# A change to a kernel

A Trainium2 kernel in raw Bass. Each change is traced through the code before it is run; then its result is given, and at the end why.

## The inputs

From the reference program:

~~~python
kernel_name = 'mk_hybrid_d1_jaxref_r4_7a97df'
~~~

The reference program's inputs, by name, type and shape:

~~~text
L0_attn_a_x: float32 [8, 512, 256]
L0_attn_a_c_attn_w: float32 [768, 256]
L0_attn_a_c_attn_b: float32 [768]
L0_attn_a_q2l_w: float32 [32, 16]
L0_attn_a_q2l_b: float32 [32]
L0_attn_a_kv2l_w: float32 [32, 16]
L0_attn_a_kv2l_b: float32 [32]
L0_attn_a_l2o_w: float32 [16, 32]
L0_attn_a_l2o_b: float32 [16]
L0_attn_a_wqk_w: float32 [32, 32]
L0_attn_a_wqk_b: float32 [32]
L0_attn_a_cproj_w: float32 [256, 256]
L0_attn_a_cproj_b: float32 [256]
L0_attn_b_gamma: float32 [256]
L0_attn_b_beta: float32 [256]
L0_attn_b_in_w: float32 [256, 1024]
L0_attn_b_conv_w: float32 [512, 4]
L0_attn_b_conv_b: float32 [512]
L0_attn_b_xproj_w: float32 [512, 96]
L0_attn_b_dt_w: float32 [64, 512]
L0_attn_b_dt_b: float32 [512]
L0_attn_b_A_log: float32 [512, 16]
L0_attn_b_D_skip: float32 [512]
L0_attn_b_conv_w_b: float32 [512, 4]
L0_attn_b_conv_b_b: float32 [512]
L0_attn_b_xproj_w_b: float32 [512, 96]
L0_attn_b_dt_w_b: float32 [64, 512]
L0_attn_b_dt_b_b: float32 [512]
L0_attn_b_A_log_b: float32 [512, 16]
L0_attn_b_D_skip_b: float32 [512]
L0_attn_b_merge_w: float32 [1024, 512]
L0_attn_b_out_w: float32 [512, 256]
L0_ffn_w_gate: float32 [704, 256]
L0_ffn_w_up: float32 [704, 256]
L0_ffn_w_down: float32 [256, 704]
~~~

## The kernel

This version passes the check below. Parts that the changes do not touch are left out, as marked.

~~~python
from contextlib import ExitStack
from itertools import chain
import numpy as np
import concourse.bass as bass
from concourse import mybir
from concourse.alu_op_type import AluOpType as ALU
ACT = mybir.ActivationFunctionType
AX = mybir.AxisListType
F32 = mybir.dt.float32
BF16 = mybir.dt.bfloat16
I32 = mybir.dt.int32
P = 128
B, T, C = 8, 512, 256
TT = T // P
CK = C // P
H, HD, L = 16, 16, 32
HL = H * L
MT = HL // P
F = 704
FT = (F + P - 1) // P
FR = F - (FT - 1) * P
FH = F // 2
BLK = 16
DI, DS, DC, DR = 512, 16, 4, 64
DT = DI // P
PAD = DC - 1
TP = T + 2 * PAD
XD = DR + 2 * DS
EPS = 1e-5
NP, NQ = 2 * DT, DS // 2
NU = NP * NQ
NK = B * NU
NG = B * NP
SLOTS, BS, CS = 4, 2, 3
ADDED, SHARED = range(21, 43), ()
YB = 2
SB = (3, 4, 5, 6, 7)
SCALE = float(L) ** -0.5
NEG = -1e30
MAGIC = 1.5 * 2.0 ** 22
EXPONENT = 0x7F800000
LEAST, MOST = -1e-22, 1e25
TIE = 1.0 + 2.0 ** -22
EXP_SET = "natural_log_exp_and_others"
class Steps:
    def __init__(self, sem, known):
        self.sem, self.known = sem, known
        self.n = 0
        self.names = {}
    def mark(self, *name):
        self.n += 1
        if name:
            self.names[name] = self.n
        return 1
    def at(self, *name):
        return self.known.get(name, 1)
    def table(self):
        return self.names
HEADS = [(r, m) for a in range(2) for m in range(MT) for r in (2 * a, 2 * a + 1)]
def attention_steps():
    order, at, ready_t, ready_p = [], {}, {}, {}
    def place():
        for t in sorted(ready_t):
            if len(order) >= ready_t[t]:
                ready_p[t] = len(order) + 4
                del ready_t[t]
                order.append(("T", t, 0, 0))
                return True
        for t in sorted(ready_p):
            if len(order) >= ready_p[t]:
                del ready_p[t]
                order.append(("P", t, 0, 0))
                return True
        return False
    for t in range(TT):
        n = T // ((t + 1) * P)
        for o in range(0, H, n):
            while o % 2 == 0 and place():
                pass
            at[t, o + n - 1] = len(order)
            order.append(("S", t, o, n))
        ready_t[t] = len(order) + 7
    while ready_t or ready_p:
        if not place():
            order.append(("N", 0, 0, 0))
    return order, at
STEPS, HEAD_AT = attention_steps()
NS = len(STEPS)
LAST = [HEAD_AT[t, H - 1] for t in range(TT)]
RING = {i: n for n, i in enumerate(i for i in range(NS) if STEPS[i][0] == "S")}
BY_RING = {n: i for i, n in RING.items()}
def before(i, kinds, stride):
    i -= stride
    while i >= 0 and STEPS[i][0] not in kinds:
        i -= stride
    return i
def earlier(i, n):
    return BY_RING.get(RING[i] - n, -1)
def mixed_with(i):
    kind, t, o, n = STEPS[i]
    return i if n > 1 or o % 2 else i + 1
MERGE_N, FFN_N, LAT_N, ATT_N, PREP_N = 18, 53, 26, NS + 3, 32
PREP_EARLY = 25
VISITS = {
    "merge": (1, 5, 4, 0, 1, 0, 1, 0, 1, 5),
    "ffn2": (2, 4, 0, 6, 0, 11, 2, 6, 3, 4, 3, 4, 3, 5),
    "lat": (1, 2, 2, 2, 1, 0, 3, 2, 4, 2, 0, 2, 0, 5, 0),
    "att": (0, 2, 2, 1, 1, 1, 2, 1, 0, 3, 1, 0, 2, 1, 4, 4, 1, 0, 0, 2, 1, 1,
            0, 3, 0, 2, 0, 4, 1, 1, 2, 1, 3, 1, 0, 4, 1, 2, 3, 0, 1, 3, 0, 0, 3),
    "ffn1": (5, 2, 7, 9, 2, 5, 3, 4, 2, 6, 5, 3),
    "early": (2, 3, 4, 0, 1, 1, 0, 0, 6, 0, 2, 6),
    "late": (1, 0, 0, 0, 0, 0, 0, 1, 1, 0, 4, 0, 0, 0, 0),
}
def pace(b):
    stages = ["merge"]
    if b >= 1:
        stages += ["ffn2"]
    if b + 1 < B:
        stages += ["lat", "att", "ffn1", "early", "late"]
    out = [n for s in stages for n in VISITS[s]]
    assert len(out) <= 2 * NU, len(out)
    return out + [0] * (2 * NU - len(out))
def advance(side, visits):
    for _ in range(visits):
        next(side)
def drain(side):
    for _ in side:
        pass
def hybrid_block(nc, known, d, out):
    with ExitStack() as ctx:
        def sb(name, shape, dt=F32):
            return ctx.enter_context(nc.sbuf_tensor("sb_" + name, shape, dt))
        def sem(name):
            return ctx.enter_context(nc.semaphore(name))
        def scratch(name, shape):
            return nc.dram_tensor(name, shape, F32, kind="Internal").ap()
        ident = sb("ident", [P, P])
        identb = sb("identb", [P, P], BF16)
        maskb = sb("maskb", [P, P], BF16)
        cos, sin = sb("cos", [P, T]), sb("sin", [P, T])
        ones = sb("ones", [L + 1, P])
        zerob = sb("zerob", [P, P], BF16)
        e16 = sb("e16", [1, 17])
        w_lat = [[sb(f"w_lat{w}{r}", [P, CK, HL]) for r in range(2)] for w in range(2)]
        b_lat = sb("b_lat", [P, 2 * 2 * MT])
        w_qk = sb("w_qk", [P, P])
        b_qk = sb("b_qk", [P, 1])
        w_v = sb("w_v", [P, CK, C])
        biases = sb("biases", [L + 1, C])
        b_v, b_proj = biases[0:1], biases[L:L + 1]
        w_proj = sb("w_proj", [P, MT, C])
        w_gu = sb("w_gu", [P, CK, 2 * F])
        w_down = sb("w_down", [P, FT, C])
        w_in = sb("w_in", [P, CK, 2 * DI])
        w_conv = sb("w_conv", [P, 2, DT, DC])
        b_conv = sb("b_conv", [P, 2, DT])
        w_x = sb("w_x", [P, 2, DT, XD])
        w_dt = sb("w_dt", [DR, 2, DI])
        b_dt = sb("b_dt", [P, 2, DT])
        neg_a = sb("neg_a", [P, 2, DT, DS])
        d_skip = sb("d_skip", [P, 2, DT])
        w_merge = sb("w_merge", [P, 2 * DT, DI])
        w_out = sb("w_out", [P, DT, C])
        gamma, beta = sb("gamma", [P, CK]), sb("beta", [P, CK])
        x, xin = sb("x", [P, TT, C]), sb("xin", [P, TT, C])
        stats = sb("stats", [P, 2, TT, 6])
        moment = sb("moment", [P, 2, 5, TT])
        mean, var, ve = sb("mean", [P, 2, TT]), sb("var", [P, 2, TT]), sb("ve", [P, 2, TT])
        rstd, rstd3, ve3 = sb("rstd", [P, 2, TT]), sb("rstd3", [P, TT]), sb("ve3", [P, TT])
        own_rows = sb("own_rows", [P, 4])
        minus_half, minus_one = sb("minus_half", [P, TT]), sb("minus_one", [P, 1])
        nmax, esum, einv = sb("nmax", [P, TT * H]), sb("esum", [P, TT * H]), sb("einv", [P, TT * H])
        NB, XB = F // BLK, 2 * C // BLK
        q_amax, q_s, q_r = sb("q_amax", [P, NB]), sb("q_s", [P, NB]), sb("q_r", [P, NB])
        qx_amax, qx_s, qx_r = sb("qx_amax", [P, 2, XB]), sb("qx_s", [P, 2, XB]), sb("qx_r", [P, 2, XB])
        ARENA = 29200
        arena = sb("arena", [P, ARENA])
        place = [0]
        def area(*shape, start=None, rows=P):
            if start is not None:
                place[0] = start
            n = int(np.prod(shape))
            a = place[0]
            place[0] += n
            assert place[0] <= ARENA, place[0]
            v = arena[0:rows, a:a + n]
            if len(shape) == 2:
                v = v.rearrange("p (a b) -> p a b", b=shape[1])
            if len(shape) == 3:
                v = v.rearrange("p (a b c) -> p a b c", b=shape[1], c=shape[2])
            return v
        ycat = area(2 * DT, T, start=0)
        soft = area(4, T)
        zt = soft[:, 3]
        dt, u, xcr = area(2, T), area(2, T), area(2, T)
        rows_b, rows_c = [area(2, T) for _ in range(BS)], [area(2, T) for _ in range(CS)]
        dBu = [area(2, T) for _ in range(SLOTS)]
        at_xT = place[0]
        xT, xh, xq = area(CK, T), area(TT, C), area(TT, C)
        W = place[0]
        lat = [area(MT, T, start=W), area(MT, T)]
        val = area(TT * C + HD)
        at_cs = place[0]
        cs, sn = area(2, T), area(2, T)
        pr, prT = area(2, T, start=at_cs), area(3, T)
        yT, einv_wide = area(T, start=at_xT), area(T)
        qz = area(MT, 4, P)
        qnx = [area(2 * C, start=W), area(2 * C)]
        sg, hh, qn, qm = area(F), area(F), area(F), area(F)
        qmx = sg[:, 0:2 * C]
        hq = area(2, F)
        hqT = area(2, FT, P)
        xs = area(DT, TP, start=W)
        xc = [area(DT, T), arena[:, at_xT + CK * T:W].rearrange("p (a b) -> p a b", b=T)]
        xds = [area(T, rows=XD), area(T, rows=XD)]
        zs = area(DT, T)
        zraw = zs
        yg = arena[:, W:W + DT * T].rearrange("p (a b) -> p a b", b=T)
        qn_w, qm_w = [area(F, start=0), area(F)], [area(F), area(F)]
        wat = area(3 * H, C, rows=HD)
        rows_gu = area(2 * F * CK)
        rows_d = area(CK * F)
        qk17, bq17 = area(2, 2 * L, rows=17), area(3 * H, rows=17)
        kv2l_a, l2oT, mt17 = area(17, rows=L), area(HD, rows=L), area(HD, rows=17)
        lob = area(HD, rows=1)
        a_log = area(2, DT * DS)
        psum = ctx.enter_context(nc.psum_tensor("banks", [P, 8, T], F32))
        rows_bc = scratch("rows_bc", (B, 2, 2 * DS, T))
        kept_x = scratch("kept_x", (B, P, TT, C))
        kept_zs = scratch("kept_zs", (B, P, DT, T))
        kept_xc = scratch("kept_xc", (B, 2, P, DT, T))
        kept_z = scratch("kept_z", (B, 2, P, DT, T))
        s_w, s_xin, s_out = sem("weights_loaded"), sem("x_loaded"), sem("out_stored")
        s_rows = [sem("b_c_rows_stored_0"), sem("b_c_rows_stored_1")]
        s_kept_x, s_kept_zs = sem("residual_stored"), sem("gate_stored")
        s_kept_xc = [sem("xc_stored_0"), sem("xc_stored_1")]
        s_kept_z = [sem("dt_input_stored_0"), sem("dt_input_stored_1")]
        s_x, s_yg = sem("residual_loaded"), sem("gate_loaded")
        s_zt = sem("dt_input_loaded")
        s_xcr = [sem("xc_loaded_0"), sem("xc_loaded_1")]
        s_b = [sem(f"b_spread_{i}") for i in range(BS)]
        s_c = [sem(f"c_spread_{i}") for i in range(CS)]
        V = Steps(sem("vector_steps"), known.get("V", {}))
        A = Steps(sem("scalar_steps"), known.get("A", {}))
        E = Steps(sem("tensor_steps"), known.get("E", {}))
        G = Steps(sem("gpsimd_steps"), known.get("G", {}))
        def col(ap, n):
            return ap.rearrange("(a p) -> p a", p=n)
        loads = [
            (ident[:, :], d["c_ident"]), (identb[:, :], d["c_identb"]), (maskb[:, :], d["c_mask"]),
            (cos[:, :], d["c_cos"]), (sin[:, :], d["c_sin"]),
            (ones[0:1, :], d["c_ones"]), (ones[L:L + 1, :], d["c_ones"]), (e16[:, :], d["c_e16"]),
            (wat, d["c_attn_w"].rearrange("(s j) c -> j s c", j=HD)),
            (bq17[0:HD], d["c_attn_b"].rearrange("(s j) -> j s", j=HD)),
            (bq17[HD:HD + 1], d["c_ones"][:, 0:3 * H]),
            (kv2l_a[:, 0:HD], d["kv2l_w"]), (kv2l_a[:, HD:HD + 1], d["kv2l_b"].rearrange("(a b) -> a b", b=1)),
            (l2oT, d["l2o_w"].rearrange("o l -> l o")),
            (lob, d["l2o_b"].rearrange("(a b) -> a b", a=1)),
            (b_proj, d["cproj_b"].rearrange("(a b) -> a b", a=1)),
            (w_in[:, :, :], d["in_w"].rearrange("(a p) n -> p a n", p=P)),
            (w_merge[:, :, :], d["merge_w"].rearrange("(a p) n -> p a n", p=P)),
            (w_out[:, :, :], d["out_w"].rearrange("(a p) n -> p a n", p=P)),
            (gamma[:, :], col(d["gamma"], P)), (beta[:, :], col(d["beta"], P)),
        ]
        for w, name in enumerate(("q2l", "kv2l")):
            loads += [(qk17[0:HD, w, 0:L], d[name + "_w"].rearrange("l j -> j l")),
                      (qk17[HD:HD + 1, w, 0:L], d[name + "_b"].rearrange("(a b) -> a b", b=1))]
        for r in range(4):
            loads += [(w_qk[L * r:L * r + L, L * r:L * r + L], d["wqk_w"].rearrange("m l -> l m")),
                      (b_qk[L * r:L * r + L, :], d["wqk_b"].rearrange("(a b) -> a b", b=1))]
            loads += [(w_proj[L * r:L * r + HD], d["cproj_t"].rearrange("(g j o) c -> j o g c", j=4, o=HD)[r])]
        rg = rows_gu.rearrange("p (a b) -> p a b", b=C)
        full = FT - 1
        loads += [
            (rg[:, 0:full], d["w_gate"][0:full * P].rearrange("(a p) c -> p a c", p=P)),
            (rg[0:FR, full], d["w_gate"][full * P:F]),
            (rg[FR:P, full], d["w_up"][0:P - FR]),
            (rg[:, FT:2 * full + 1], d["w_up"][P - FR:F].rearrange("(a p) c -> p a c", p=P)),
            (rows_d.rearrange("p (a b) -> p a b", b=F), d["w_down"].rearrange("(a p) f -> p a f", p=P)),
        ]
        for s, e in enumerate(("", "_b")):
            loads += [
                (w_conv[:, s], d["conv_w" + e].rearrange("(a p) k -> p a k", p=P)),
                (b_conv[:, s], col(d["conv_b" + e], P)),
                (w_x[:, s], d["xproj_w" + e].rearrange("(a p) n -> p a n", p=P)),
                (w_dt[:, s], d["dt_w" + e]),
                (b_dt[:, s], col(d["dt_b" + e], P)),
                (a_log[:, s].rearrange("p (a n) -> p a n", n=DS), d["A_log" + e].rearrange("(a p) n -> p a n", p=P)),
                (d_skip[:, s], col(d["D_skip" + e], P)),
            ]
        LOADED = 16 * len(loads)
        def by_block(ap):
            return ap.rearrange("p (a e) -> p a e", e=BLK)
        def by_scale(scales, n):
            return scales[:, 0:n // BLK].unsqueeze(2).to_broadcast([P, n // BLK, BLK])
        def weight_rows(i):
            return rows_gu[:, i * F:i * F + F] if i < 2 * CK else rows_d[:, (i - 2 * CK) * F:(i - 2 * CK) * F + F]
        def pair(tiles, which):
            return tiles[:, 2 * which:2 * which + 2].rearrange("p a b -> p (a b)")
        x_dram = d["x"].rearrange("b (t p) c -> b p t c", p=P)
        out_dram = out.rearrange("b (t p) c -> b p t c", p=P)
        def unit(K):
            b, k = divmod(K, NU)
            p, q = divmod(k, NQ)
            return b, p, q, p // DT, p % DT
        def added(K):
            return K % NU in ADDED
        def shared(K):
            return K % NU in SHARED
        def tile_at(t):
            return 9 + 8 * t
        def lat_banks(j):
            return (SB[0], SB[1]) if j in (0, 2, 4, 5, 6) else (SB[2], SB[3])
        LAT_AT = (4, 6, 8, 10, 12, 15, 18, 20)
        def prep_bank(m):
            return SB[(2 + m) % 4]
        def dt_bank(m):
            return (SB[0], SB[1], SB[3], SB[2])[m]
        block = ctx.enter_context(nc.Block())
        def idle(n):
            for _ in range(n):
                yield
        @block.sync
        def _(sp):
            sp.wait_ge(V.sem, V.at("cleared"))
            for dst, src in loads:
                sp.dma_start(dst, src, allow_slow_non_contiguous=True).then_inc(s_w, 16)
            def merge(c, n):
                latest = min((c + 2 if n is None else n) - 1, B - 1)
                for v in range(MERGE_N):
                    if v == 0:
                        if c == B - 1:
                            store_out(c - 1)
                            sp.wait_ge(s_out, 16 * c)
                        if latest >= 0:
                            done = 16 * (latest + 1)
                            sp.wait_ge(s_kept_x, done)
                            sp.wait_ge(s_kept_zs, done)
                            for s in range(2):
                                sp.wait_ge(s_kept_xc[s], done)
                                sp.wait_ge(s_kept_z[s], done)
                                sp.wait_ge(s_rows[s], done)
                        if n is not None:
                            if n >= 1:
                                sp.wait_ge(V.sem, V.at("attended", n - 1, TT - 1))
                            sp.dma_start(xin[:, :, :], x_dram[n]).then_inc(s_xin, 16)
                        if c is not None:
                            sp.dma_start(yg, kept_zs[c]).then_inc(s_yg, 16)
                            sp.dma_start(x[:, :, :], kept_x[c]).then_inc(s_x, 16)
                    yield
            def store_out(c):
                sp.wait_ge(V.sem, V.at("ffn_out", c, 1, TT - 1))
                sp.dma_start(out_dram[c], x[:, :, :]).then_inc(s_out, 16)
            def latents(n):
                for v in range(LAT_N):
                    if v == 3 and n >= 2:
                        store_out(n - 2)
                    yield
            def prep(n):
                for v in range(PREP_N):
                    if v == 6:
                        sp.wait_ge(G.sem, G.at("residual", n))
                        sp.dma_start(kept_x[n], x[:, :, :]).then_inc(s_kept_x, 16)
                    if v == 17:
                        sp.wait_ge(A.sem, A.at("z", n, DT - 1))
                        sp.dma_start(kept_zs[n], zs).then_inc(s_kept_zs, 16)
                    for s, first in ((0, 19), (1, 25)):
                        if v == first:
                            sp.wait_ge(A.sem, A.at("xc", n, s, DT - 1))
                            sp.dma_start(kept_xc[n, s], xc[s]).then_inc(s_kept_xc[s], 16)
                        if v == first + 2:
                            sp.wait_ge(A.sem, A.at("xds", n, s))
                            sp.dma_start(rows_bc[n, s], xds[s][DR:XD]).then_inc(s_rows[s], 16)
                        if v == first + 5:
                            sp.wait_ge(A.sem, A.at("zraw", n, s, DT - 1))
                            sp.dma_start(kept_z[n, s], zraw).then_inc(s_kept_z[s], 16)
                    yield
            def beside(c, n):
                yield from merge(c, n)
                if c is not None:
                    yield from idle(FFN_N)
                if n is not None:
                    yield from latents(n)
                    yield from idle(ATT_N + FFN_N)
                    yield from prep(n)
            def load_z(g):
                b, p = divmod(g, NP)
                s, m = divmod(p, DT)
                if g >= 1:
                    sp.wait_ge(G.sem, G.at("soft_sum", g - 1))
                sp.wait_ge(s_kept_z[s], 16 * (b + 1))
                sp.dma_start(zt, kept_z[b, s, :, m]).then_inc(s_zt, 16)
            def load_xc(g):
                b, p = divmod(g, NP)
                s, m = divmod(p, DT)
                if g >= 2:
                    sp.wait_ge(V.sem, V.at("ycat", g - 2))
                sp.wait_ge(s_kept_xc[s], 16 * (b + 1))
                sp.dma_start(xcr[:, g % 2], kept_xc[b, s, :, m]).then_inc(s_xcr[g % 2], 16)
            def spread_b(K):
                b, p, q, s, m = unit(K)
                if m == 0 and q == 0:
                    sp.wait_ge(s_rows[s], 16 * (b + 1))
                if K >= BS:
                    sp.wait_ge(G.sem, G.at("dBu", K - BS))
                rows = rows_bc[b, s, 2 * q:2 * q + 2]
                sp.dma_start(rows_b[K % BS], rows.unsqueeze(0).to_broadcast([P, 2, T])).then_inc(s_b[K % BS], 16)
            def spread_c(K):
                b, p, q, s, m = unit(K)
                if m == 0 and q == 0:
                    sp.wait_ge(s_rows[s], 16 * (b + 1))
                if K >= CS and shared(K - CS):
                    sp.wait_ge(G.sem, G.at("hc", K - CS))
                elif K >= CS:
                    sp.wait_ge(V.sem, V.at("hc", K - CS, 1))
                rows = rows_bc[b, s, DS + 2 * q:DS + 2 * q + 2]
                sp.dma_start(rows_c[K % CS], rows.unsqueeze(0).to_broadcast([P, 2, T])).then_inc(s_c[K % CS], 16)
            drain(beside(None, 0))
            load_z(0)
            load_xc(0)
            for K in range(BS):
                spread_b(K)
            for K in range(CS):
                spread_c(K)
            for K in range(BS, BS + 2):
                spread_b(K)
            load_z(1)
            for b in range(B):
                visits = pace(b)
                side = beside(b - 1 if b >= 1 else None, b + 1 if b + 1 < B else None)
                for k in range(NU):
                    K = b * NU + k
                    g, q = divmod(K, NQ)
                    advance(side, visits[2 * k])
                    if K + BS + 2 < NK:
                        spread_b(K + BS + 2)
                    if K + CS < NK:
                        spread_c(K + CS)
                    if q == 0 and g + 1 < NG:
                        load_xc(g + 1)
                    if q == NQ - 2 and g + 2 < NG:
                        load_z(g + 2)
                    advance(side, visits[2 * k + 1])
            drain(beside(B - 1, None))
            store_out(B - 1)
            sp.wait_ge(s_out, 16 * B)
        @block.vector
        def _(v):
            def after(n):
                v.wait_ge(V.sem, n)
            def amax(src, dst, *name):
                v.tensor_reduce(dst, by_block(src), AX.X, ALU.max, apply_absolute_value=True).then_inc(V.sem, V.mark())
            def scales(amax_, s):
                after(V.n)
                v.tensor_scalar(s, amax_, 1.0 / 6.0, 1e-12, ALU.mult, ALU.max).then_inc(V.sem, V.mark())
                after(V.n)
                v.tensor_scalar(amax_, s, TIE, None, ALU.mult).then_inc(V.sem, V.mark())
            def inverse(amax_, r):
                after(V.n)
                v.reciprocal(r, amax_).then_inc(V.sem, V.mark())
            def scaled(src, r, qn_, n):
                after(V.n)
                v.tensor_tensor(by_block(qn_), by_block(src), by_scale(r, n), ALU.mult).then_inc(V.sem, V.mark())
            def exponents(qn_, qm_):
                after(V.n)
                v.tensor_scalar(qm_.bitcast(I32), qn_.bitcast(I32), EXPONENT, None, ALU.bitwise_and
                                ).then_inc(V.sem, V.mark())
            def magic(qm_):
                after(V.n)
                v.tensor_scalar(qm_, qm_, 1.0, MAGIC, ALU.max, ALU.mult).then_inc(V.sem, V.mark())
            def add_magic(qn_, qm_):
                after(V.n)
                v.tensor_tensor(qn_, qn_, qm_, ALU.add).then_inc(V.sem, V.mark())
            def grid(qn_, qm_, *name):
                after(V.n)
                v.tensor_tensor(qn_, qn_, qm_, ALU.subtract).then_inc(V.sem, V.mark("grid", *name))
            def tile_stats(w, src, t):
                v.bn_stats(stats[:, w, t], src).then_inc(V.sem, V.mark())
            def moments(w):
                after(V.n)
                v.tensor_tensor(moment[:, w, 0], stats[:, w, :, 1], stats[:, w, :, 4], ALU.add).then_inc(V.sem, V.mark())
                v.tensor_tensor(moment[:, w, 1], stats[:, w, :, 1], stats[:, w, :, 4], ALU.subtract
                                ).then_inc(V.sem, V.mark())
                v.tensor_tensor(moment[:, w, 2], stats[:, w, :, 2], stats[:, w, :, 5], ALU.add).then_inc(V.sem, V.mark())
                after(V.n)
                v.tensor_scalar(mean[:, w], moment[:, w, 0], 0.5, None, ALU.mult).then_inc(V.sem, V.mark())
                v.scalar_tensor_tensor(moment[:, w, 3], moment[:, w, 1], 0.25, moment[:, w, 1], ALU.mult, ALU.mult
                                       ).then_inc(V.sem, V.mark())
            def variance(w, *name):
                after(V.n)
                v.scalar_tensor_tensor(var[:, w], moment[:, w, 2], 1.0 / C, moment[:, w, 3], ALU.mult, ALU.add
                                       ).then_inc(V.sem, V.mark())
                after(V.n)
                v.tensor_scalar(ve[:, w], var[:, w], EPS, None, ALU.add).then_inc(V.sem, V.mark("var", *name))
            def normalize(w, src, dst, t, *name):
                v.tensor_scalar(dst[:, t], src[:, t], mean[:, w, t:t + 1], rstd[:, w, t:t + 1], ALU.subtract, ALU.mult
                                ).then_inc(V.sem, V.mark(*name))
            def merge(c, n):
                for i in range(MERGE_N):
                    if n is not None:
                        if i == 1:
                            v.wait_ge(s_xin, 16 * (n + 1))
                        if i in (1, 2):
                            tile_stats(0, xin[:, 2 * i - 2], 2 * i - 2)
                            tile_stats(0, xin[:, 2 * i - 1], 2 * i - 1)
                        if i == 4:
                            moments(0)
                        if i == 5:
                            variance(0, n, "first")
                    if c is not None:
                        if i in (3, 6, 8, 11):
                            j = (3, 6, 8, 11).index(i)
                            v.wait_ge(E.sem, E.at("merged", c, j))
                            if j == 0:
                                v.wait_ge(s_yg, 16 * (c + 1))
                            v.tensor_tensor(yg[:, j], yg[:, j], psum[:, SB[j]], ALU.mult
                                            ).then_inc(V.sem, V.mark("yg", c, j))
                        if 13 <= i < 13 + TT:
                            t = i - 13
                            v.wait_ge(E.sem, E.at("mamba", c, t))
                            if t == 0:
                                v.wait_ge(s_x, 16 * (c + 1))
                            v.tensor_tensor(x[:, t], x[:, t], psum[:, SB[t], 0:C], ALU.add
                                            ).then_inc(V.sem, V.mark("mixed_in", c, t))
                        if 14 <= i < 14 + TT:
                            v.wait_ge(V.sem, V.at("mixed_in", c, i - 14))
                            tile_stats(1, x[:, i - 14], i - 14)
                    yield
            def ffn(b, f):
                for i in range(FFN_N):
                    if i == 0:
                        moments(1)
                        variance(1, b, "ffn", f)
                    if i in (2, 5):
                        w = i // 3
                        if w == 0:
                            v.wait_ge(G.sem, G.at("rstd", b, "ffn", f))
                        normalize(1, x, xh, 2 * w)
                        normalize(1, x, xh, 2 * w + 1)
                    for w, first in ((0, 2), (1, 6)):
                        if i == first:
                            after(V.n)
                            amax(pair(xh, w), qx_amax[:, w])
                            scales(qx_amax[:, w], qx_s[:, w])
                        if i == first + 1:
                            inverse(qx_amax[:, w], qx_r[:, w])
                            scaled(pair(xh, w), qx_r[:, w], qnx[w], 2 * C)
                            exponents(qnx[w], qmx)
                        if i == first + 2:
                            magic(qmx)
                            add_magic(qnx[w], qmx)
                        if i == first + 3:
                            grid(qnx[w], qmx, b, f, "x", w)
                    for t in range(TT):
                        d = i - tile_at(t)
                        if d == 5:
                            v.wait_ge(E.sem, E.at("up", b, f, t))
                            v.wait_ge(A.sem, A.at("silu", b, f, t))
                            v.tensor_tensor(hh.rearrange("p (a b) -> p a b", b=FH),
                                            sg.rearrange("p (a b) -> p a b", b=FH),
                                            psum[:, SB[2]:SB[3] + 1, 0:FH], ALU.mult).then_inc(V.sem, V.mark("h", b, f, t))
                        if d == 6:
                            if t >= 1:
                                v.wait_ge(G.sem, G.at("hq", b, f, t - 1))
                            v.wait_ge(V.sem, V.at("h", b, f, t))
                            amax(hh, q_amax[:, :])
                            scales(q_amax[:, :], q_s[:, :])
                        if d == 7:
                            inverse(q_amax[:, :], q_r[:, :])
                            scaled(hh, q_r, qn, F)
                        if d == 8:
                            exponents(qn, qm)
                            magic(qm)
                        if d == 9:
                            add_magic(qn, qm)
                        if d == 10:
                            grid(qn, qm, b, f, "h", t)
                        if d == 18:
                            v.wait_ge(E.sem, E.at("down", b, f, t))
                            v.tensor_tensor(x[:, t], x[:, t], psum[:, SB[4], 0:C], ALU.add
                                            ).then_inc(V.sem, V.mark("ffn_out", b, f, t))
                        if d == 19 and f == 0:
                            v.wait_ge(V.sem, V.at("ffn_out", b, f, t))
                            tile_stats(1, x[:, t], t)
                    yield
            def latents(n):
                for i in range(LAT_N):
                    if i == 0:
                        v.wait_ge(G.sem, G.at("rstd", n, "first"))
                        for t in range(TT):
                            normalize(0, xin, xh, t, "normed", n, t)
                    for j, first in enumerate(LAT_AT):
                        w, m = divmod(j, MT)
                        for r, (to, table) in enumerate(((cs, cos), (sn, sin))):
                            if i == first + 1 + r:
                                v.wait_ge(E.sem, E.at("lat_ps", n, j, r))
                                if j >= 2:
                                    v.wait_ge(G.sem, G.at("lat", n, j - 2))
                                at = (2 * w + r) * MT + m
                                v.scalar_tensor_tensor(to[:, j % 2], psum[:, lat_banks(j)[r]], b_lat[:, at:at + 1],
                                                       table[:, :], ALU.add, ALU.mult
                                                       ).then_inc(V.sem, V.mark("rope", n, j, r))
                    yield
            def attention(n):
                for i in range(ATT_N):
                    if 0 <= i - 1 < NS:
                        kind, t, o, ne = STEPS[i - 1]
                        bank = SB[(i - 1) % 3]
                        if kind == "S":
                            kl, at = (t + 1) * P, t * H + o
                            v.wait_ge(E.sem, E.at("score", n, i - 1))
                            v.tensor_reduce(nmax[:, at:at + ne],
                                            psum[:, bank, 0:ne * kl].rearrange("p (e k) -> p e k", k=kl),
# ... lines 614 to 668 left out
            def beside(c, n):
                yield from merge(c, n)
                if c is not None:
                    yield from ffn(c, 1)
                if n is not None:
                    yield from latents(n)
                    yield from attention(n)
                    yield from ffn(n, 0)
                    yield from prep(n)
            def make_ycat(g):
                b, p = divmod(g, NP)
                s, m = divmod(p, DT)
                v.wait_ge(E.sem, E.at("summed", g * NQ + NQ - 1))
                if p == 0 and b >= 1:
                    v.wait_ge(E.sem, E.at("merged", b - 1, DT - 1))
                v.scalar_tensor_tensor(ycat[:, p], xcr[:, g % 2], d_skip[:, s, m:m + 1], psum[:, YB],
                                       ALU.mult, ALU.add).then_inc(V.sem, V.mark("ycat", g))
# ... lines 686 to 717 left out
            for b in range(B):
                visits = pace(b)
                side = beside(b - 1 if b >= 1 else None, b + 1 if b + 1 < B else None)
                for k in range(NU):
                    K = b * NU + k
# ... lines 723 to 734 left out
                    for e in range(1 if shared(K) else 2):
                        if e == 0:
                            v.wait_ge(s_c[K % CS], 16 * (K // CS + 1))
                        v.wait_ge(V.sem, V.at("scan", K, e))
                        v.tensor_tensor(dBu[K % SLOTS][:, e], psum[:, e], rows_c[K % CS][:, e], ALU.mult
                                        ).then_inc(V.sem, V.mark("hc", K, e))
                    if q == 0 and g >= 1:
                        make_ycat(g - 1)
# ... lines 743 to 746 left out
        def _(g):
            def power(dst, src, *name):
                g.wait_ge(V.sem, V.at(*name[1:]))
                nc.gpsimd.tensor_tensor(dst, src, minus_half[:, :], ALU.pow).then_inc(G.sem, G.mark(*name[0]))
            def merge(c, n):
                for i in range(MERGE_N):
                    if i == 6 and n is not None:
                        power(rstd[:, 0], ve[:, 0], ("rstd", n, "first"), "var", n, "first")
                    yield
# ... lines 756 to 788 left out
            def spread_heads(n, t, a):
                nc.gpsimd.tensor_tensor(qz[:, :, 2 * a:2 * a + 2],
                                        lat[0][:, :, t * P:t * P + P].unsqueeze(2).to_broadcast([P, MT, 2, P]),
                                        own_rows[:, 2 * a:2 * a + 2].unsqueeze(1).unsqueeze(3).to_broadcast([P, MT, 2, P]),
                                        ALU.mult).then_inc(G.sem, G.mark("qz", n, t, a))
            def attention(n):
                for i in range(ATT_N):
                    for t in range(1, TT):
                        for a in range(2):
                            at = HEAD_AT[t - 1, 8 * a + 7]
                            if i == at + 1:
                                g.wait_ge(E.sem, E.at("score", n, at))
                                spread_heads(n, t, a)
                    yield
            def prep(n):
                for i in range(PREP_N):
                    if i == 1:
                        power(rstd[:, 1], ve[:, 1], ("rstd", n, "prep"), "var", n, "prep")
                    if i == 3:
                        power(rstd3[:, :], ve3[:, :], ("rstd3", n), "var3", n)
                    if i == 5:
                        nc.gpsimd.tensor_tensor(x[:, :, :], x[:, :, :], xh[:, :, :], ALU.add
                                                ).then_inc(G.sem, G.mark("residual", n))
                    yield
            def beside(c, n):
                yield from merge(c, n)
                if c is not None:
                    yield from ffn(c, 1)
                if n is not None:
                    yield from latents(n)
                    yield from attention(n)
                    yield from ffn(n, 0)
                    yield from prep(n)
            def soft_sums(p):
                g.wait_ge(A.sem, A.at("soft_back", p))
                nc.gpsimd.tensor_tensor(soft[:, 1], soft[:, 1], soft[:, 3], ALU.add).then_inc(G.sem, G.mark("soft_sum", p))
                nc.gpsimd.tensor_tensor(soft[:, 0], soft[:, 0], soft[:, 2], ALU.subtract
                                        ).then_inc(G.sem, G.mark("soft_rest", p))
            def make_dt(p):
                if p >= 2:
                    g.wait_ge(A.sem, A.at("dA", (p - 2) * NQ + NQ - 1, 1))
                g.wait_ge(G.sem, G.at("soft_rest", p))
                nc.gpsimd.tensor_tensor(dt[:, p % 2], soft[:, 0], soft[:, 1], ALU.add).then_inc(G.sem, G.mark("dt", p))
            def make_u(p):
                edge = 0 if p % NP < DT else T - 1
                g.wait_ge(G.sem, G.at("dt", p))
                g.wait_ge(s_xcr[p % 2], 16 * (p // 2 + 1))
                nc.gpsimd.tensor_tensor(u[:, p % 2], dt[:, p % 2], xcr[:, p % 2], ALU.mult).then_inc(G.sem, G.mark("u", p))
                g.wait_ge(G.sem, G.at("u", p))
                nc.gpsimd.memset(dt[:, p % 2, edge:edge + 1], MOST).then_inc(G.sem, G.mark("edge", p))
            def make_dBu(K):
                p = K // NQ
                g.wait_ge(s_b[K % BS], 16 * (K // BS + 1))
                if K >= SLOTS:
                    g.wait_ge(E.sem, E.at("summed", K - SLOTS))
                if K % NQ == 0:
                    g.wait_ge(G.sem, G.at("u", p))
                nc.gpsimd.tensor_tensor(dBu[K % SLOTS], u[:, p % 2].unsqueeze(1).to_broadcast([P, 2, T]), rows_b[K % BS],
                                        ALU.mult).then_inc(G.sem, G.mark("dBu", K))
            def weigh_state(K):
                g.wait_ge(V.sem, V.at("scan", K, 1))
                g.wait_ge(s_c[K % CS], 16 * (K // CS + 1))
                nc.gpsimd.tensor_tensor(dBu[K % SLOTS][:, 1], dBu[K % SLOTS][:, 1], rows_c[K % CS][:, 1], ALU.mult
                                        ).then_inc(G.sem, G.mark("hc", K))
            def add_states(K):
                g.wait_ge(V.sem, V.at("hc", K, 1))
                nc.gpsimd.tensor_tensor(dBu[K % SLOTS][:, 0], dBu[K % SLOTS][:, 0], dBu[K % SLOTS][:, 1], ALU.add
                                        ).then_inc(G.sem, G.mark("pair", K))
# ... lines 857 to 866 left out
            for b in range(B):
                visits = pace(b)
                side = beside(b - 1 if b >= 1 else None, b + 1 if b + 1 < B else None)
                for k in range(NU):
                    K = b * NU + k
# ... lines 872 to 889 left out
        def _(a):
            def copy(dst, src, *name):
                nc.scalar.activation(dst, src, ACT.Copy).then_inc(A.sem, A.mark(*name))
# ... lines 893 to 969 left out
                def tap(s, m):
                    o = 0 if s == 0 else 2 * PAD
                    nc.scalar.activation(xc[s][:, m], xs[:, m, o:o + T], ACT.Identity, bias=b_conv[:, s, m:m + 1],
                                         scale=w_conv[:, s, m, 0:1]).then_inc(A.sem, A.mark("tap", n, s, m))
# ... lines 974 to 1013 left out
            def beside(c, n):
                yield from idle(MERGE_N)
                if c is not None:
                    yield from ffn(c, 1)
                if n is not None:
                    yield from latents(n)
                    yield from attention(n)
                    yield from ffn(n, 0)
                    yield from prep(n)
# ... lines 1023 to 1042 left out
            for c in range(FT):
                M = P if c < FT - 1 else FR
                copy(w_down[0:M, c], psum[0:M, c // 2, (c % 2) * C:(c % 2) * C + C], "set_up")
            nc.scalar.preload_act_table_set(EXP_SET)
            def soft_in(p):
                b, i = divmod(p, NP)
                s, m = divmod(i, DT)
                a.wait_ge(s_zt, 16 * (p + 1))
                if p >= 1:
                    a.wait_ge(G.sem, G.at("dt", p - 1))
                nc.scalar.activation(soft[:, 0], zt, ACT.Abs, bias=b_dt[:, s, m:m + 1]
                                     ).then_inc(A.sem, A.mark("soft_abs", p))
                nc.scalar.activation(soft[:, 1], zt, ACT.Relu, bias=b_dt[:, s, m:m + 1]
                                     ).then_inc(A.sem, A.mark("soft_relu", p))
            def soft_exp(p):
                a.wait_ge(A.sem, A.at("soft_abs", p))
                nc.scalar.activation(soft[:, 0], soft[:, 0], ACT.Exp, scale=-1.0).then_inc(A.sem, A.mark("soft_exp", p))
                a.wait_ge(A.sem, A.at("soft_exp", p))
                nc.scalar.activation(soft[:, 2], soft[:, 0], ACT.Identity, bias=1.0).then_inc(A.sem, A.mark("soft_one", p))
            def soft_ln(p):
                a.wait_ge(A.sem, A.at("soft_one", p))
                nc.scalar.activation(soft[:, 3], soft[:, 2], ACT.Ln).then_inc(A.sem, A.mark("soft_ln", p))
                a.wait_ge(A.sem, A.at("soft_ln", p))
                nc.scalar.activation(soft[:, 2], soft[:, 2], ACT.Identity, bias=minus_one[:, :]
                                     ).then_inc(A.sem, A.mark("soft_back", p))
            def factors(K, e):
                b, p, q, s, m = unit(K)
                if q == 0 and e == 0:
                    a.wait_ge(G.sem, G.at("edge", K // NQ))
                if K >= 1 and e == 1 and shared(K - 1):
                    a.wait_ge(V.sem, V.at("scan", K - 1, e))
                elif K >= 1:
                    a.wait_ge(V.sem, V.at("hc", K - 1, e))
                nc.scalar.activation(psum[:, e], dt[:, (K // NQ) % 2], ACT.Exp,
                                     scale=neg_a[:, s, m, 2 * q + e:2 * q + e + 1]).then_inc(A.sem, A.mark("dA", K, e))
# ... lines 1078 to 1083 left out
            for b in range(B):
                visits = pace(b)
                side = beside(b - 1 if b >= 1 else None, b + 1 if b + 1 < B else None)
                for k in range(NU):
                    K = b * NU + k
# ... lines 1089 to 1103 left out
        def _(pe):
            def accumulate(dst, pairs, *name):
                for i, (lhs, rhs) in enumerate(pairs):
                    mm = pe.matmul(dst, lhs, rhs, start=(i == 0), stop=(i == len(pairs) - 1))
                if name:
                    mm.then_inc(E.sem, E.mark(*name))
            def turn(dst, src, *name):
                mm = pe.transpose(dst, src, ident[0:src.shape[0], 0:src.shape[0]])
                if name:
                    mm.then_inc(E.sem, E.mark(*name))
            summing = [False]
            def keep_busy():
                if summing[0]:
                    pe.matmul(psum[:, YB], zerob[:, :], identb[:, :].unsqueeze(1).to_broadcast([P, T // P, P]),
                              start=False, stop=False)
# ... lines 1119 to 1141 left out
            def ffn(b, f):
                for i in range(FFN_N):
# ... lines 1144 to 1154 left out
                    for t in range(TT):
# ... lines 1156 to 1168 left out
                        if d in (12, 14):
# ... lines 1170 to 1178 left out
                            for c in (range(4), range(4, FT))[half]:
                                M = P if c < FT - 1 else FR
# ... lines 1181 to 1324 left out
            def beside(c, n):
                yield from merge(c, n)
                if c is not None:
                    yield from ffn(c, 1)
                if n is not None:
                    yield from latents(n)
                    yield from attention(n)
                    yield from ffn(n, 0)
                    yield from prep(n)
            def state_sum(K):
# ... lines 1335 to 1340 left out
                for e in range(last + 1):
                    if e == 1 and shared(K):
                        pe.wait_ge(G.sem, G.at("hc", K))
                    elif not added(K):
                        pe.wait_ge(V.sem, V.at("hc", K, e))
                    mm = pe.matmul(psum[:, YB], ident[:, :], dBu[K % SLOTS][:, e],
                                   start=(q == 0 and e == 0), stop=(q == NQ - 1 and e == last))
# ... lines 1348 to 1384 left out
            for c in range(FT):
                M = P if c < FT - 1 else FR
# ... lines 1387 to 1393 left out
            for b in range(B):
                visits = pace(b)
                side = beside(b - 1 if b >= 1 else None, b + 1 if b + 1 < B else None)
                for k in range(NU):
                    K = b * NU + k
# ... lines 1399 to 1405 left out
def constants():
# ... lines 1407 to 1409 left out
    tile4 = lambda a: np.ascontiguousarray(np.tile(np.repeat(a, 2, axis=-1).T, (P // L, 1)).astype(np.float32))
# ... lines 1411 to 1423 left out
def kernel(**inputs):
# ... lines 1425 to 1433 left out
    for _ in range(2):
        nc = bacc.Bacc("TRN2", target_bir_lowering=False, num_devices=1)
        d = {n: nc.dram_tensor("in_" + n, a.shape, mybir.dt.from_np(a.dtype), kind="ExternalInput").ap()
             for n, a in data.items()}
        out = nc.dram_tensor("out_x", (B, T, C), F32, kind="ExternalOutput").ap()
# ... lines 1439 to 1442 left out
~~~

## The check

Each version is built for the chip and then run in the instruction-level simulator with its race detector on. The run must end, and the outputs must be finite and agree with the reference within bounds. A version can fail by a data race, a semaphore race, a deadlock, NaN or inf, wrong values, a read of memory that it has not written, or a refusal by the build. The simulator fills memory that was never written with NaN and refuses most reads of bytes that still belong to an earlier tile.

## Change 1, to the kernel above

~~~diff
--- before.py
+++ after.py
@@ -32,7 +32,7 @@
 NK = B * NU
 NG = B * NP
 SLOTS, BS, CS = 4, 2, 3
-ADDED, SHARED = range(21, 43), ()
+ADDED, SHARED = (), (5, 7, 9, 11) + tuple(range(43, NU, 2))
 YB = 2
 SB = (3, 4, 5, 6, 7)
 SCALE = float(L) ** -0.5
~~~

### Trace

1. The diff has one hunk. `SHARED` goes from `()` to `(5, 7, 9, 11) + tuple(range(43, NU, 2))`, and `ADDED` stays `range(21, 43)`. Through `shared(K)` it touches `spread_c`, `factors`, the vector `hc` loop, `weigh_state`, `state_sum`, buffers `dBu` and `rows_c`, PSUM bank 1, and the G, V and E semaphores.

2. Index sets. `NP = 8`, `NQ = 8`, so `NU = 64`. Shared units are 5, 7, 9, 11, 43, 45, ..., 63: 15 per batch, 120 over eight batches. `ADDED` covers 21 to 42, so no unit is in both sets and the `pair` path of `add_states` is not mixed with the new one.

3. Operands of the new GpSimd instruction. `weigh_state` multiplies `dBu[K % SLOTS][:, 1]` by `rows_c[K % CS][:, 1]` in place. Both are slices of `arena`, which is SBUF, fp32, `[128, 512]`. GpSimd has no PSUM access and none is asked for. For this to be right, the scan of e=1 must leave its state in `dBu`, but that scan is in omitted lines, so its destination for a shared unit is not visible.

4. PSUM bank 1. For K=6, e=1, `factors` now takes `a.wait_ge(V.sem, V.at("scan", K - 1, e))`. The vector `hc` loop runs `range(1 if shared(K) else 2)`, so `psum[:, 1]` has no `hc` reader for K=5. The completed scan is the last printed user of those factors. Bank 0 still waits on `hc(5, 0)`. This closes, given the scan destination of step 3.

5. Does the tensor engine sum half-weighted data? For e=1 the line is `pe.wait_ge(G.sem, G.at("hc", K))`, and for e=0 it is `V.at("hc", K, 0)`. Slot 1 (K=5) is refilled by `make_dBu(9)`, which waits on `summed` of 5. `dBu` reuse is covered on both halves. The last unit, 63 of a batch, takes the same waits, and its `stop` falls on e=last.

6. Could this be a cycle? `weigh_state(5)` waits on `scan(5,1)` and on `s_c[2] >= 32`. The latter comes from `spread_c(5)`, which waits on `hc(2, 1)`. None of these waits on `G hc(5)`. Placement of `weigh_state` in the GpSimd loop is omitted; the printed waits alone form no cycle.

7. Now the `rows_c` ring, `CS = 3`. At sync iteration K=5, `spread_c(8)` rewrites `rows_c[2]`, both halves. Its branch is `if K >= CS and shared(K - CS): sp.wait_ge(G.sem, G.at("hc", K - CS))`, i.e. only `G hc(5)`. The earlier branch waited on `V hc(5, 1)`, which follows `V hc(5, 0)` in the vector queue.

8. The readers of `rows_c[2]` for K=5 are two: GpSimd on half 1, and the vector engine on half 0 through `v.tensor_tensor(dBu[...][:, e], psum[:, e], rows_c[K % CS][:, e], ...)` with e=0. Does `G hc(5)` imply that `V hc(5, 0)` has finished? `weigh_state` waits on `V.at("scan", K, 1)`. The `hc` loop comes after the omitted lines 723 to 734. In an unshared unit it waits for `scan(K, 1)` itself, so both scans are queued ahead of the loop. The count for `scan(5, 1)` is then reached before `hc(5, 0)` completes. Vector FIFO order cannot help, since the count belongs to the earlier instruction.

9. Is there another path to the sync queue? In iteration 5, `spread_b(10)` waits on `dBu(7)`; that waits on `summed(3)`, covering only unit 3. `make_dBu(8)` would give `summed(4)`, and `make_dBu(9)` needs `summed(5)`, which itself needs `G hc(5)`, so it cannot precede `weigh_state(5)`. `factors(6, 0)` waits on `hc(5, 0)`, but neither `spread_c` nor `weigh_state` waits on that activation. `s_c` counts earlier DMAs. `load_xc` and `load_z` look at older groups. Side work may carry an incidental later vector wait at some units, but no printed one is tied to unit K.

10. Middle and last trips repeat it. `spread_c(48)` after shared unit 45 rewrites `rows_c[0]` with only `G hc(45)`, and `spread_c(66)` follows unit 63. In time, the GpSimd multiply is slower than the vector one (the Trainium skill's GPSIMD page gives about twice the vector cost for two inputs), so the values would usually be right. That is timing and not an order.

11. Weighing. PSUM reuse, `dBu` reuse and operand legality close on printed waits. What stays open is the DMA write of `rows_c[K % CS][:, 0]` against the vector read by `hc(K, 0)`, first at K=5. The forecast is a data race reported there. The remaining doubt is an ordering hidden in the omitted GpSimd or vector lines, or in side work.

Verdict before the run: it fails with a data race (chance of passing: 36 in 100).

### Result

The version failed with a data race.

~~~text
RaceCondition: Single-core race (core 0)
WRITE(sb_arena) without proper synchronization with prior op READ(sb_arena) which is DVE instruction #318, but this WRITE is only synchronized with DVE instructions through #313. The current op is SDMA packets on HWDGE queue of SP (qSPDynamicHW) engines 0,1,2,3,4,5,6,7,8,9,10,11,12,13,14,15 (#88 on engine 0).
Prior Instruction I-3447 : DVE TensorTensor wait:S[vector_steps]>=312 out=[dt.float32@sb_arena_set+15360:[[29200, 128], [1, 512]]] in=[dt.float32@banks_set:[[4096, 128], [1, 512]], dt.float32@sb_arena_set+13312:[[29200, 128], [1, 512]]] op=AluOpType.mult  update:S[vector_steps]++1
Current Instruction I-179 :  SP DMACopy wait:S[gpsimd_steps]>=52 out=[dt.float32@sb_arena_set+13312:[[29200, 128], [1, 1024]]] in=[dt.float32@rows_bc_set+8192:[[0, 128], [1, 1024]]] queue=qSPDynamicHW mode=Copy oob_is_err=True cce_op=AluOpType.bypass single_packet=False ant_dge_precooked=True  update:S[c_spread_2]+=16
~~~

## Trying a fix

Step 8 found this. Offset 13312 is `rows_c[2]`, read by `hc(5, 0)` into 15360, `dBu[1]`; `spread_c(8)` carries only `gpsimd_steps>=52`, reaching DVE #313, not #318. Its shared branch must also wait for the vector reader of half 0, directly before the overwriting DMA.

~~~diff
--- before.py
+++ after.py
@@ -411,4 +411,5 @@
                     sp.wait_ge(s_rows[s], 16 * (b + 1))
                 if K >= CS and shared(K - CS):
+                    sp.wait_ge(V.sem, V.at("hc", K - CS, 0))
                     sp.wait_ge(G.sem, G.at("hc", K - CS))
                 elif K >= CS:
~~~

Both readers of a shared unit's `rows_c` slot now finish before `spread_c` rewrites it: `hc(K - CS, 0)` on V and `hc(K - CS)` on G. The mark exists for every unit, and it needs only older spreads, so the printed waits form no cycle. No memory is added. The left-out scan destination and `weigh_state` placement could still hide a second fault, but the printed `dBu` and PSUM reuse closes, so a pass is likely. Chance of passing: 88 in 100.

The patched version passed the check.

The pass confirms that the added V wait closes the reported race and that no other fault in the simulator lay behind it; the patched version was not run on a chip. It cures the fault. It gives up the overlap of a refill with vector's half-0 read, which was never safe. `SHARED` stays as change 1 set it, `weigh_state` is untouched by both diffs, and the printed code shows no further place to mend.

## Why change 1 failed

The rule, from the message and the code: a refill must be ordered after each reader of its slot. With `SHARED = ()` the other branch waited on `V.at("hc", K - CS, 1)`, later in the vector queue than half 0's read, so one wait covered both halves.

A chip could be harmed: the overview skill page calls unsynced concurrent access a real hazard, and a late vector multiply for unit 5 could read unit 8's C row.

The trace in hindsight. Steps 7 and 8 decided it. Step 1 is false where it says that `ADDED` stays `range(21, 43)`, and step 2 repeats it with "`ADDED` covers 21 to 42": the new line sets `ADDED` to `()`, so no unit is added. That no unit is in both sets still holds, and unit 5 was in neither version's `ADDED`, so the forecast is untouched. One detail in step 9 is also false: "In iteration 5, `spread_b(10)` waits on `dBu(7)`". `K + BS + 2` is 9, so it is `spread_b(9)`; the wait on `dBu(7)` and its `summed(3)` are right, and the conclusion stands.

Steps 3, 4 and 8 leaned on omitted vector lines for the scan's destination and place. The result settles step 11's doubt for unit 5: no hidden or side ordering reached the half-0 read. The patched version's pass settles, for the simulator, the scan destination and the absence of a cycle left open in steps 3 and 6.

To carry over. When one of a buffer's two readers moves to another engine, check that the refill is ordered after the completion of each reader, by a wait on that reader or on something that is itself ordered after it; here the moved reader's semaphore covered the other engine only as far as its own wait reached.
